# Filler matmuls on TensorE at the start of attention, at its end and at the start of the experts phase, to keep the array clock up

A Trainium2 kernel in raw Bass, reviewed for correctness before it was run.

## The reference

~~~python
import numpy as np
import jax
import jax.numpy as jnp
def _softmax(x, axis=-1):
    return jax.nn.softmax(x, axis=axis)
def _gelu(x):
    return jax.nn.gelu(x, approximate=True)
def _silu(x):
    return jax.nn.silu(x)
def _sigmoid(x):
    return jax.nn.sigmoid(x)
def _layernorm(x, axis=-1, eps=1e-05):
    m = jnp.mean(x, axis=axis, keepdims=True)
    v = jnp.var(x, axis=axis, keepdims=True)
    return (x - m) / jnp.sqrt(v + eps)
def _scatter_add(tgt, idx, src, axis=0):
    return tgt.at[idx].add(src)
def _segment_sum(src, seg, n):
    return jax.ops.segment_sum(src, seg, n)
kernel_name = 'mk_seq_postln_d1_jaxref_r4_5e6651'
def setup_inputs(seed: int=0):
    np.random.seed(seed)
    _w = jnp.asarray
    def _L0_attn_setup():
        import math
        import jax, jax.numpy as jnp
        import numpy as np
        B, S, DIM, HEADS = (1, 512, 256, 16)
        HEAD_DIM = DIM // HEADS
        key = jax.random.key(seed)
        ks = jax.random.split(key, 6)
        scale = DIM ** (-0.5)
        x = jax.random.normal(ks[0], (B, S, DIM), jnp.float32)
        wq = jax.random.normal(ks[1], (DIM, DIM), jnp.float32) * scale
        wk = jax.random.normal(ks[2], (DIM, DIM), jnp.float32) * scale
        wv = jax.random.normal(ks[3], (DIM, DIM), jnp.float32) * scale
        wo = jax.random.normal(ks[4], (DIM, DIM), jnp.float32) * scale
        pope_bias = -jax.random.uniform(ks[5], (HEADS, HEAD_DIM), jnp.float32) * 3.0
        return {'x': x, 'wq': wq, 'wk': wk, 'wv': wv, 'wo': wo, 'pope_bias': pope_bias}
    _L0_attn_in = _L0_attn_setup()
    def _L0_ffn_setup():
        import math
        import jax, jax.numpy as jnp
        import numpy as np
        D_MODEL = 256
        D_HIDDEN = 1024
        N_EXPERTS = 8
        TOP_K = 2
        CAPACITY_FACTOR = 1.25
        key = jax.random.key(seed)
        ks = jax.random.split(key, 8)
        s = 0.02
        x = jax.random.normal(ks[0], (4, 512, D_MODEL), dtype=jnp.float32)
        router_w = jax.random.normal(ks[1], (D_MODEL, N_EXPERTS), dtype=jnp.float32) * s
        router_b = jnp.zeros((N_EXPERTS,), dtype=jnp.float32)
        w1 = jax.random.normal(ks[2], (N_EXPERTS, D_MODEL, D_HIDDEN), dtype=jnp.float32) * s
        b1 = jnp.zeros((N_EXPERTS, D_HIDDEN), dtype=jnp.float32)
        w2 = jax.random.normal(ks[3], (N_EXPERTS, D_HIDDEN, D_MODEL), dtype=jnp.float32) * s
        b2 = jnp.zeros((N_EXPERTS, D_MODEL), dtype=jnp.float32)
        return {'x': x, 'router_w': router_w, 'router_b': router_b, 'w1': w1, 'b1': b1, 'w2': w2, 'b2': b2}
    _L0_ffn_in = _L0_ffn_setup()
    _d = {'L0_attn_x': _L0_attn_in['x'], 'L0_attn_wq': _L0_attn_in['wq'], 'L0_attn_wk': _L0_attn_in['wk'], 'L0_attn_wv': _L0_attn_in['wv'], 'L0_attn_wo': _L0_attn_in['wo'], 'L0_attn_pope_bias': _L0_attn_in['pope_bias'], 'L0_ffn_router_w': _L0_ffn_in['router_w'], 'L0_ffn_router_b': _L0_ffn_in['router_b'], 'L0_ffn_w1': _L0_ffn_in['w1'], 'L0_ffn_b1': _L0_ffn_in['b1'], 'L0_ffn_w2': _L0_ffn_in['w2'], 'L0_ffn_b2': _L0_ffn_in['b2']}
    _x0 = _d['L0_attn_x']
    _d['L0_attn_x'] = jax.random.normal(jax.random.fold_in(jax.random.key(seed), 1), (4, 1024, 256), dtype=_x0.dtype)
    del _x0
    return _d
def reference(L0_attn_x, L0_attn_wq, L0_attn_wk, L0_attn_wv, L0_attn_wo, L0_attn_pope_bias, L0_ffn_router_w, L0_ffn_router_b, L0_ffn_w1, L0_ffn_b1, L0_ffn_w2, L0_ffn_b2):
    def _L0_attn_ref(x, wq, wk, wv, wo, pope_bias):
        import math
        import jax, jax.numpy as jnp
        import numpy as np
        B, S, DIM, HEADS = (1, 512, 256, 16)
        HEAD_DIM = DIM // HEADS
        B_, S_, C = x.shape
        H = HEADS
        D = C // H
        q = jnp.einsum('bsc,oc->bso', x, wq).reshape(B_, S_, H, D).transpose(0, 2, 1, 3)
        k = jnp.einsum('bsc,oc->bso', x, wk).reshape(B_, S_, H, D).transpose(0, 2, 1, 3)
        v = jnp.einsum('bsc,oc->bso', x, wv).reshape(B_, S_, H, D).transpose(0, 2, 1, 3)
        inv_freqs = 10000.0 ** (-(jnp.arange(D, dtype=jnp.float32) / D))
        pos = jnp.arange(S_, dtype=jnp.float32)
        freqs = pos[:, None] * inv_freqs[None, :]
        bias = jnp.clip(pope_bias, -2.0 * math.pi, 0.0)
        freqs_with_bias = freqs[None, :, :] + bias[:, None, :]
        q_mag = jax.nn.softplus(q)
        k_mag = jax.nn.softplus(k)
        qp = freqs[None, None, :, :]
        kp = freqs_with_bias[None, :, :, :]
        q_embed = jnp.stack([q_mag * jnp.cos(qp), q_mag * jnp.sin(qp)], axis=-1).reshape(B_, H, S_, 2 * D)
        k_embed = jnp.stack([k_mag * jnp.cos(kp), k_mag * jnp.sin(kp)], axis=-1).reshape(B_, H, S_, 2 * D)
        scores = jnp.einsum('bhsd,bhtd->bhst', q_embed, k_embed) / D ** 0.5
        attn = jax.nn.softmax(scores, axis=-1)
        out = jnp.einsum('bhst,bhtd->bhsd', attn, v)
        out = out.transpose(0, 2, 1, 3).reshape(B_, S_, C)
        return jnp.einsum('bsc,oc->bso', out, wo)
    def _L0_ffn_ref(x, router_w, router_b, w1, b1, w2, b2):
        import math
        import jax, jax.numpy as jnp
        import numpy as np
        D_MODEL = 256
        D_HIDDEN = 1024
        N_EXPERTS = 8
        TOP_K = 2
        CAPACITY_FACTOR = 1.25
        B, T, D = x.shape
        N = B * T
        E = N_EXPERTS
        capacity = max(1, math.ceil(N / E * CAPACITY_FACTOR))
        x_flat = x.reshape(N, D)
        logits = x_flat.astype(jnp.float32) @ router_w + router_b
        gates = jax.nn.softmax(logits, axis=-1)
        _, topk_idx = jax.lax.top_k(gates, TOP_K)
        expert_mask = jax.nn.one_hot(topk_idx, E, dtype=jnp.int32).sum(1)
        pos = jnp.cumsum(expert_mask, axis=0) - 1
        expert_mask = expert_mask * (pos < capacity)
        valid = expert_mask > 0
        pos_c = jnp.where(valid, pos, capacity)
        e_idx = jnp.broadcast_to(jnp.arange(E), (N, E))
        dispatched = x_flat[:, None, :] * valid[:, :, None].astype(x.dtype)
        buf = jnp.zeros((E, capacity + 1, D), x.dtype).at[e_idx.ravel(), pos_c.ravel()].add(dispatched.reshape(N * E, D))
        buf = buf[:, :capacity]
        h = jax.nn.gelu(jnp.einsum('ecd,edh->ech', buf, w1) + b1[:, None, :], approximate=False)
        out = jnp.einsum('ech,ehd->ecd', h, w2) + b2[:, None, :]
        pos_g = jnp.minimum(pos_c, capacity - 1)
        gathered = out[e_idx, pos_g]
        weights = (gates * valid).astype(x.dtype)
        y = jnp.einsum('ned,ne->nd', gathered, weights)
        return y.reshape(B, T, D)
    x = L0_attn_x
    x = _layernorm(x + _L0_attn_ref(x, L0_attn_wq, L0_attn_wk, L0_attn_wv, L0_attn_wo, L0_attn_pope_bias), axis=-1)
    x = _layernorm(x + _L0_ffn_ref(x, L0_ffn_router_w, L0_ffn_router_b, L0_ffn_w1, L0_ffn_b1, L0_ffn_w2, L0_ffn_b2), axis=-1)
    return x
_drawn_inputs = setup_inputs
def setup_inputs(seed=0):
    import zlib
    import numpy as np
    out = dict(_drawn_inputs(seed))
    spreads = {'L0_ffn_router_b': (0.0, 0.473), 'L0_ffn_b1': (0.0, 0.8), 'L0_ffn_b2': (0.0, 0.4)}
    factors = {}
    for name, (base, spread) in spreads.items():
        noise = np.random.default_rng([zlib.crc32(name.encode()), seed]).standard_normal(out[name].shape)
        drawn = base * np.exp(spread * noise) if base else spread * noise
        out[name] = jnp.asarray(drawn.astype(out[name].dtype))
    for name, factor in factors.items():
        out[name] = (out[name] * factor).astype(out[name].dtype)
    return out
~~~

## The kernel before

This version passed the check below.

Parts that the change does not touch are left out, as marked.

~~~python
from contextlib import ExitStack
import concourse.bass as bass
from concourse import mybir
F32 = mybir.dt.float32
F32R = mybir.dt.float32r
BF16 = mybir.dt.bfloat16
I32 = mybir.dt.int32
ALU = mybir.AluOpType
ACT = mybir.ActivationFunctionType
AX = mybir.AxisListType
P = 128
BATCH, SEQ, DIM, HEADS = 4, 1024, 256, 16
HD = DIM // HEADS
EXPERTS, HIDDEN = 8, 1024
TOKENS = BATCH * SEQ
CAP = -(-TOKENS * 5 // (EXPERTS * 4))
SLOTS = EXPERTS * CAP
EPS = 1e-5
PI = 3.1415927410125732
KC = DIM // P
TB = SEQ // P
GH = 4
GROUPS = HEADS // GH
HALF = SEQ // 2
STEPS = 2 * TB
NG = BATCH * GROUPS
NSTEP = NG * STEPS
ROWS = 2 * HD
TERMS = ((0, 0), (0, 1), (1, 0))
BOUND = 60.0
ST = CAP // P
HK = HIDDEN // P
CH = CAP // 2
GATES = DIM
TOKEN = DIM + EXPERTS
WIDE = TOKEN + 1
OOB = 2 * SLOTS
# ... lines 38 to 86 left out
UNITS = [(b, 0, TB) for b in range(BATCH - 1)] + [(BATCH - 1, 0, TB // 2), (BATCH - 1, TB // 2, TB)]
ORDER = [(blk // 2, blk % 2) for blk in range(2 * NG - 4)] + [(NG - 2, 0), (NG - 1, 0), (NG - 2, 1), (NG - 1, 1)]
LOOP = dict(project=(10, 12, 16, 18), rstd=19, norm=21, pairs=(22, 25, 27, 30), turn=(24, 26, 28, 31),
            router=(25, 27, 29, 32), exp=33, top=35, place=40)
TAIL = [LOOP] * (BATCH - 1) + [
    dict(project=(-10, -9, -7, -6), rstd=-4, norm=-4, pairs=(-4, -3), exp=-3, top=-3, place=-2),
    dict(place=1)]
def build(nc, x_d, xT_d, wq_d, wk_d, wv_d, wo_d, bias_d, wr_d, br_d, w1_d, b1_d, w2_d, b2_d,
# ... lines 95 to 103 left out
    split_d = nc.dram_tensor("split_scratch", (2, BATCH, 2, HEADS, 2 * HD, SEQ), F32).ap()
    disp_d = nc.dram_tensor("dispatched", (SLOTS, WIDE), F32).ap()
    sum_d = nc.dram_tensor("sum_scratch", (TOKENS + CAP, DIM), F32).ap()
    with ExitStack() as both:
        sb2 = lambda name, shape, dt=F32: both.enter_context(nc.sbuf_tensor(name, shape, dt))
# ... lines 109 to 113 left out
        attention(nc, jobs, soft_at, number, first, last, x_d, xT_d, wq_d, wk_d, wv_d, wo_d, bias_d, wr_d,
                  br_d, trig_d, ident_d, tri_d, blocks_d, rev_d, base_d, blank_d, number_d, wop_d, woz_d, w1_d,
                  w2_d, split_d, disp_d, sum_d, ident, areas)
        experts(nc, w1_d, b1_d, w2_d, b2_d, tile_d, disp_d, sum_d, ident, areas, out)
def weight_views(areas):
    area_k, area_q, area_s = areas
# ... lines 120 to 124 left out
def attention(nc, jobs, soft_at, number, first, last, x_d, xT_d, wq_d, wk_d, wv_d, wo_d, bias_d, wr_d, br_d,
              trig_d, ident_d, tri_d, blocks_d, rev_d, base_d, blank_d, number_d, wop_d, woz_d, w1_d, w2_d,
              split_d, disp_d, sum_d, ident, areas):
    with ExitStack() as ctx:
        sb = lambda name, shape, dt=F32: ctx.enter_context(nc.sbuf_tensor(name, shape, dt))
        sem = lambda name: ctx.enter_context(nc.semaphore(name))
# ... lines 131 to 143 left out
        blocks = sb("blocks", [P, P], BF16)
        square = sb("square", [P, 4, HALF], BF16)
        rev = sb("rev", [P, TB, EXPERTS])
        slot_base = sb("slot_base", [P, TB, EXPERTS])
        blank = sb("blank", [P, WIDE])
        token_no = sb("token_no", [P, BATCH * TB])
        ang = sb("ang", [P, 6, KC])
        xT = sb("xT", [P, KC, SEQ])[:]
# ... lines 152 to 160 left out
        qst, kst = [[stack[:, qk] for stack in stacks] for qk in range(2)]
        row_ones = sb("row_ones", [P, P], F32R)
        row_maxs = [sb(f"row_max{i}", [P, SEQ], F32R) for i in range(2)]
        val = [sb(f"val{i}", [P, TB, HEADS, HD + 1]) for i in range(2)]
        NPB, NSB = 4, 3
# ... lines 166 to 184 left out
        spsum = [ctx.enter_context(nc.psum_tensor(f"spsum{i}", [P, 2, HALF], F32)) for i in range(NSB)]
        opsum = ctx.enter_context(nc.psum_tensor("opsum", [P, HALF], F32))
        misc = ctx.enter_context(nc.psum_tensor("misc", [P, HALF], F32))
        s_bias, s_krow = sem("s_bias"), sem("s_krow")
        s_wqk, s_trig, s_wv = sem("s_wqk"), sem("s_trig"), sem("s_wv")
        s_setup, s_sums = sem("s_setup"), sem("s_sums")
# ... lines 191 to 208 left out
        s_logit, s_gexp, s_mask, s_idx = sem("s_logit"), sem("s_gexp"), sem("s_mask"), sem("s_idx")
        s_scat, s_x1d, s_x1l = sem("s_scat"), sem("s_x1d"), sem("s_x1d_last")
        g_full, g_free, g_row = sem("s_gen_full"), sem("s_gen_free"), sem("s_gen_row")
        GEN = 2 * GH * TB
        NCONST = 9
        block = ctx.enter_context(nc.Block(no_gpsimd_drain=True))
        early = sum(len(jobs.get(s, ())) for s in range(first, 0))
        late = sum(len(jobs.get(s, ())) for s in range(first, NSTEP + 1))
        banks = [misc, *(b[:, 0, :] for b in spsum)]
        def bank(job):
            n = number[job]
            if n < early:
                return banks[n % len(banks)]
            return banks[(n - late) % len(banks)] if n >= late else misc
        def last_bank(t):
            n = t - TB // 2
            return spsum[(2, 0)[n // 2]][:, n % 2, :]
        def jobs_at(s):
            return jobs.get(s, ())
# ... lines 228 to 276 left out
        def _(sp):
# ... lines 278 to 286 left out
            sp.dma_start(br[:], br_d.to_broadcast((P, EXPERTS))).then_inc(s_const, 16)
            sp.dma_start(ident[:], ident_d).then_inc(s_const, 16)
            sp.dma_start(tri_f[:], tri_d).then_inc(s_const, 16)
            sp.dma_start(blocks_f[:], blocks_d).then_inc(s_const, 16)
# ... lines 291 to 355 left out
            for grp in range(NG):
# ... lines 357 to 364 left out
                if 1 <= grp < NG - 2:
                    fill(grp + 1)
                if grp % GROUPS == 0 and b < BATCH - 1:
                    sp.wait_ge(s_full, number["qk", 2 * b + 1, 3] + 1)
                    sp.dma_start(xT, xT_d[b + 1]).then_inc(s_xT, 16)
                if grp % GROUPS == 1 and b:
                    if b >= 2:
                        sp.wait_ge(s_scat, 16 * 2 * TB * (b - 1))
                        sp.wait_ge(s_x1d, 16 * (b - 1))
                    sp.dma_start(ress[b % 2][:, :, 0:DIM], x_d[b]).then_inc(s_res, 16)
# ... lines 375 to 379 left out
            for u in range(len(UNITS)):
                if UNITS[u][0] == BATCH - 1:
                    write_x1(sp, u, s_x1l)
            sp.wait_ge(s_x1l, 16 * (len(UNITS) - BATCH + 1))
        @block.gpsimd
        def _(pool):
            pool.memset(row_ones[:].bitcast(F32), 1.0).then_inc(s_krow, 1)
            def clear_slots():
                pool.wait_ge(s_blank, 16)
# ... lines 389 to 394 left out
            def split_rest(c, i):
# ... lines 396 to 400 left out
                if c:
                    pool.tensor_tensor(square[:, i], raw[:], raw[:], ALU.mult).then_inc(s_square, 1)
                pool.wait_ge(s_hi, u + 1)
                pool.tensor_tensor(split[u % 2][:, 1], embs[u % 2][:], split[u % 2][:, 0].bitcast(F32),
# ... lines 405 to 407 left out
            def save(u):
                if UNITS[u][0] < BATCH - 1:
                    write_x1(pool, u, s_x1d)
                pool.wait_ge(s_x1, rows_ready[u + 1])
                pool.wait_ge(s_idx, 2 * u + (2 if UNITS[u][0] < BATCH - 1 else 1))
                pool.wait_ge(s_zero, 32)
            def scatter(u, tiles):
                last, res = UNITS[u][0] == BATCH - 1, ress[UNITS[u][0] % 2]
                for k, t in ([(k, t) for k in range(2) for t in tiles] if last else
                             [(k, t) for t in tiles for k in range(2)]):
                    if last and k and t == tiles[0]:
                        pool.wait_ge(s_idx, 2 * u + 2)
                    pool.indirect_dma_start(
                        disp_d, bass.IndirectOffsetOnAxis(ap=scatter_idx[:, k, t:t + 1], axis=0),
                        res[:, t, :], None, bounds_check=SLOTS - 1,
                        oob_is_err=False).then_inc(s_scat, 16)
            def normalise(blk):
                if blk:
# ... lines 426 to 428 left out
            for s in range(first, last + 1):
# ... lines 430 to 435 left out
                for u, (b, t0, t1) in enumerate(UNITS):
                    t = s - (STEPS * GROUPS * (b + 1) + TAIL[u]["place"])
                    if t == 0:
                        save(u)
                    if b < BATCH - 1 and t % 2 == 0 and t0 <= t // 2 < t1:
                        scatter(u, (t // 2,))
                    elif b == BATCH - 1 and t == 0:
                        scatter(u, range(t0, t1))
            pool.wait_ge(s_scat, 16 * 2 * TB * BATCH)
            pool.wait_ge(s_x1d, 16 * (BATCH - 1))
        @block.scalar
        def _(act):
# ... lines 448 to 455 left out
            def softplus(u):
                soft = softs[u % 2]
                if u < 4:
                    act.wait_ge(s_full, number["qk", 0, u] + 1)
                    if u >= 2:
                        act.wait_ge(s_raw, u - 1)
                    chained(act.activation(soft[:], bank(("qk", 0, u))[:], ACT.Abs))
                else:
                    act.wait_ge(s_abs, u - 3)
                chained(act.activation(soft[:], soft[:], ACT.Exp, scale=-1.0 if u < 4 else 1.0))
                act.activation(soft[:], soft[:], ACT.Ln, bias=1.0).then_inc(s_soft, 1)
            def first_square(u):
                act.wait_ge(s_raw, u + 1)
                act.activation(square[:, u], raws[u % 2][:], ACT.Square).then_inc(s_square, 1)
            def rstd_guess(u):
                _, t0, t1 = UNITS[u]
# ... lines 472 to 485 left out
            for s in range(first, last + 1):
                if 0 <= s < NSTEP:
                    for u in (2 * s, 2 * s + 1):
                        act.wait_ge(s_score, u + 1)
                        if u >= NPB:
                            act.wait_ge(s_pv, (u - NPB) // 2 + 1)
                        act.activation(prob[u % NPB][:], spsum[u % NSB][:].rearrange("p a n -> p (a n)"),
                                       ACT.Exp, scale=HD ** -0.5).then_inc(s_exp, 1)
                for u in softplus_at(s):
# ... lines 495 to 507 left out
            for t in range(TB // 2, TB):
                ins = act.activation(ress[(BATCH - 1) % 2][:, t, 0:DIM], last_bank(t)[:, 0:DIM], ACT.Identity,
                                     bias=rs[:, 7, t:t + 1], scale=lnt[:, 4, t:t + 1])
            ins.then_inc(s_x1, 1)
            gates_exp(u)
        @block.tensor
        def _(pe):
# ... lines 515 to 522 left out
            def run(job):
                kind, c, i = (*job, 0)[:3]
                misc = bank(job)
                begin(job)
                if kind == "qk":
# ... lines 528 to 542 left out
                elif kind == "norms":
                    pe.wait_ge(s_setup, 1)
                    pe.wait_ge(s_square, 4 * c + 4)
                    for j in range(4):
                        ins = pe.matmul(misc[32 * j:32 * (j + 1), :], blocks[:, 0:P:4], square[:, j],
                                        start=True, stop=True)
                elif kind == "count":
                    pe.wait_ge(s_top, c + 1)
                    ins = pe.matmul(misc[0:1, 0:P], tops[:], ident[:], start=True, stop=True)
                elif kind == "project":
                    b, _, t1 = UNITS[c]
# ... lines 554 to 560 left out
                elif kind == "means":
                    pe.wait_ge(s_const, 16 * NCONST)
                    pe.wait_ge(s_krow, 1)
                    for k in range(KC):
                        ins = pe.matmul(misc[:, 0:EXPERTS], row_ones[:].bitcast(F32), wr[:, k, :],
                                        start=k == 0, stop=k == KC - 1)
                elif kind == "fold":
# ... lines 568 to 580 left out
                elif kind == "turn":
                    pe.wait_ge(s_x1, rows_ready[c] + i - UNITS[c][1] // 2 + 1)
                    for t in range(2):
                        for k in range(KC):
                            ins = pe.transpose(misc[:, P * (KC * t + k):P * (KC * t + k + 1)],
                                               ress[UNITS[c][0] % 2][:, 2 * i + t, P * k:P * (k + 1)],
                                               ident[:])
                elif kind == "router":
                    pe.wait_ge(s_free, number["turn", c, i] + 1)
# ... lines 590 to 593 left out
                elif kind == "place":
                    pe.wait_ge(s_mask, c + 1)
                    _, t0, t1 = UNITS[c]
                    pos = misc[:, 0:(t1 - t0) * EXPERTS].rearrange("p (t e) -> p t e", e=EXPERTS)
                    pe.matmul(pos, tri[:], mask[:, t0:t1], start=True, stop=False)
                    for t in range(t0, t1 - 1):
                        pe.matmul(pos[:, t - t0 + 1:, :], ones[:],
                                  mask[:, t:t + 1, :].to_broadcast((P, t1 - 1 - t, EXPERTS)),
                                  start=False, stop=False)
                    ins = pe.matmul(pos, ones[:],
                                    before[:].unsqueeze(1).to_broadcast((P, t1 - t0, EXPERTS)),
                                    start=False, stop=True)
                ins.then_inc(s_full, 1)
            def group(grp, shifted):
# ... lines 608 to 639 left out
            def aside(grp):
                with nc.body(f"shifted{grp}", parent=branched[grp], valid_engines=[pe.engine]):
                    group(grp, True)
                    pe.br(f"joined{grp}")
            def row_maxima(grp, s0):
# ... lines 645 to 660 left out
                pe.wait_ge(g_free, base + GEN + 1)
                pe.transpose(misc[0:GH * TB, 0:P], gneg[:], ident[:]).then_inc(g_full, 1)
                pe.wait_ge(g_row, 16 * GH * (grp + 1))
                pe.wait_ge(s_krow, 1)
            def scores(s, shifted):
                (grp, qh), kt = ORDER[s // TB], s % TB
                par = grp % 2
                cols = slice(HALF * qh, HALF * (qh + 1))
                for i, (a, b) in enumerate(TERMS):
                    for j in range(GH):
                        rows, u = slice(ROWS * j, ROWS * (j + 1)), 2 * s + j // 2
                        if i == 0 and j % 2 == 0 and u >= NSB:
                            pe.wait_ge(s_exp, u - NSB + 1)
                        ins = pe.matmul(spsum[u % NSB][:, j % 2, :], kst[par][rows, a, P * kt:P * (kt + 1)],
                                        qst[par][rows, b, cols], start=i == 0,
                                        stop=i == 2 and not shifted)
                        if i == 2 and not shifted and j % 2 == 1:
                            ins.then_inc(s_score, 1)
                if shifted:
                    for j in range(GH):
                        u = 2 * s + j // 2
                        ins = pe.matmul(spsum[u % NSB][:, j % 2, :], row_ones[ROWS * j:ROWS * j + 1],
                                        row_maxs[par][ROWS * j:ROWS * j + 1, cols], start=False, stop=True)
                        if j % 2 == 1:
                            ins.then_inc(s_score, 1)
            def values(s):
                (grp, _), kt = ORDER[s // TB], s % TB
                b, h0 = grp // GROUPS, GH * (grp % GROUPS)
                if s % (STEPS * GROUPS) == 0:
                    pe.wait_ge(s_free, number["v", b, 3] + 1)
                pe.wait_ge(s_exp, 2 * s + 2)
                if kt == 0 and s >= TB:
                    pe.wait_ge(s_ofree, s // TB)
                for j in range(GH):
                    ins = pe.matmul(opsum[32 * j:32 * j + HD + 1, :], val[b % 2][:, kt, h0 + j, :],
                                    prob[(2 * s + j // 2) % NPB][:, HALF * (j % 2):HALF * (j % 2 + 1)],
                                    start=kt == 0, stop=kt == TB - 1)
                ins.then_inc(s_pv, 1)
            def last_tokens(t):
                tok = slice(P * t, P * (t + 1))
                for k in range(KC):
                    pe.matmul(last_bank(t)[:, 0:TOKEN], xT[:, k, tok], unit[:, k, :], start=k == 0, stop=False)
            def last_heads(t):
                if t > TB // 2:
                    last_tokens(t)
                pe.wait_ge(s_aT, 16 * GH * (2 * NG - 1))
                tok = slice(P * t, P * (t + 1))
                pe.matmul(last_bank(t)[:, 0:TOKEN], aTs[1][:, 0, tok], woT[:, 0, :], start=False, stop=False)
                pe.matmul(last_bank(t)[:, 0:TOKEN], aTs[1][0:P // 2, 1, tok], woT[0:P // 2, 1, :],
                          start=False, stop=False)
            def last_group(t):
                n = t - TB // 2
                pe.wait_ge(s_norm, 2 * NG + n // 2)
                pe.matmul(last_bank(t)[:, 0:TOKEN], onorm[:, P * n:P * (n + 1)], woz[:], start=False, stop=True
                          ).then_inc(s_last, 1)
            for s in range(first, last + 1):
                if s == 0:
                    pe.wait_ge(s_free, early)
                if 0 <= s < NSTEP:
                    if s % STEPS == 0 and s < NSTEP - STEPS:
                        if s:
                            filled(pe, s // STEPS)
                        else:
                            pe.wait_ge(s_half, 64)
                        choose(s // STEPS)
                    continue
                if s == NSTEP:
                    last_tokens(TB // 2)
                    values(s - 1)
                    for t in range(TB // 2, TB - 1):
                        last_heads(t)
                    for t in range(TB // 2, TB - 2):
                        last_group(t)
                    last_heads(TB - 1)
                    for t in range(TB - 2, TB):
                        last_group(t)
                for job in jobs_at(s):
                    run(job)
            pe.br("attention_done")
            for grp in range(NG - 1):
                aside(grp)
            nc.switch_bb("attention_done")
        @block.vector
        def _(dve):
            links = [0]
            def link(ins):
                links[0] += 1
                ins.then_inc(s_chain, 1)
                dve.wait_ge(s_chain, links[0])
            counts = {}
            def tell(ins, s):
                counts[s.name] = counts.get(s.name, 0) + 1
                ins.then_inc(s, 1)
                dve.wait_ge(s, counts[s.name])
            link(dve.memset(opsum[:], 0.0))
            dve.wait_ge(s_bias, 16)
            link(dve.tensor_scalar(ang[:, 1, :], ang[:, 0, :], -2 * PI, 0.0, ALU.max, ALU.min))
            link(dve.tensor_scalar(ang[:, 1, :], ang[:, 1, :], PI, None, ALU.add))
            link(dve.scalar_tensor_tensor(ang[:, 2, :], ang[:, 1, :], -1.0, ang[:, 1, :], ALU.mult, ALU.min))
            tell(dve.tensor_scalar(ang[:, 2, :], ang[:, 2, :], PI / 2, None, ALU.add), s_angle)
            def key_angles(ct):
                if ct == 0:
                    dve.wait_ge(s_sin, 1)
                    dve.wait_ge(s_trig, 16)
                    link(dve.tensor_scalar(ang[:, 5, :], ang[:, 3, :], -1.0, None, ALU.mult))
                    link(dve.tensor_scalar(ang[:, 4, :], ang[:, 4, :], -1.0, None, ALU.mult))
                cosb, sinb, nsinb = ang[:, 4, ct:ct + 1], ang[:, 5, ct:ct + 1], ang[:, 3, ct:ct + 1]
                link(dve.tensor_scalar(ktrig[:, ct, 0, :], qtrig[:, 1, :], nsinb, None, ALU.mult))
                link(dve.scalar_tensor_tensor(ktrig[:, ct, 0, :], qtrig[:, 0, :], cosb,
                                              ktrig[:, ct, 0, :], ALU.mult, ALU.add))
                link(dve.tensor_scalar(ktrig[:, ct, 1, :], qtrig[:, 0, :], sinb, None, ALU.mult))
                link(dve.scalar_tensor_tensor(ktrig[:, ct, 1, :], qtrig[:, 1, :], cosb,
                                              ktrig[:, ct, 1, :], ALU.mult, ALU.add))
            def set_up():
                for i in range(2):
                    link(dve.memset(val[i][:, :, :, HD:HD + 1], 1.0))
                link(dve.memset(ones[:], 1.0))
                link(dve.memset(before[:], 0.0))
# ... lines 779 to 781 left out
                for k in range(KC):
                    link(dve.tensor_copy(unit[:, k, P * k:P * (k + 1)], ident[:]))
                tell(dve.tensor_copy(blocks[:], blocks_f[:]), s_setup)
            def split_unit(c, i):
# ... lines 786 to 789 left out
                if c == 0:
                    if u >= 2:
                        dve.wait_ge(s_square, u - 1)
                    tell(dve.scalar_tensor_tensor(raw[:], bank(("qk", 0, i))[:], 0.0, soft[:], ALU.max, ALU.add),
                         s_raw)
                    dve.sem_inc(s_free, 1)
# ... lines 796 to 807 left out
            def read_out(job):
                kind, c, i = (*job, 0)[:3]
                if kind == "qk" and c == 0:
                    return
                misc = bank(job)
                dve.wait_ge(s_full, number[job] + 1)
                if kind == "qk":
# ... lines 815 to 823 left out
                elif kind == "norms":
                    tell(dve.tensor_reduce(tops[:], misc[:], AX.X, ALU.max), s_top)
                    tell(dve.memset(pairs[:], 0.0), s_free)
                elif kind == "count":
                    tell(dve.tensor_copy(pairs[:], misc[0:1, 0:P]), s_free)
                    top, row = pairs[:, 0:P // 2], pairs[:, P // 2:]
# ... lines 830 to 855 left out
                elif kind == "tile":
                    b, t0, t1 = UNITS[c]
                    res = ress[b % 2]
                    if i == t0:
                        dve.wait_ge(s_res, 16 * BATCH)
                    link(dve.tensor_copy(rt[:, 2, i], misc[:, DIM:TOKEN]))
                    tell(dve.tensor_tensor(res[:, i, 0:DIM], misc[:, 0:DIM], res[:, i, 0:DIM], ALU.add), s_free)
# ... lines 863 to 901 left out
            def last_unit():
                u = len(UNITS) - 1
                b, t0, t1 = UNITS[u]
                T = slice(t0, t1)
# ... lines 906 to 918 left out
            def norm(u):
# ... lines 920 to 923 left out
                newton(dve, link, lnt[:, :, t0:t1])
                if UNITS[u][0] == BATCH - 1:
                    logits(t0, t1)
            def norm_pair(u, i):
# ... lines 928 to 951 left out
            def slots(u, pos):
# ... lines 953 to 962 left out
                if t0 == 0 and b:
                    dve.wait_ge(s_scat, 16 * 2 * TB * b)
                for k in range(2):
                    link(dve.tensor_tensor(rt[:, 10 + k, T], rt[:, 4 + k, T], rt[:, 9, T], ALU.mult))
# ... lines 967 to 983 left out
            def general_maxima(grp):
                dve.wait_ge(s_flag, grp // 2 + 1)
                flag = dve.value_load(flags[0:1, grp // 2:grp // 2 + 1], min_val=0, max_val=P)
                with dve.If(flag > 0):
# ... lines 988 to 992 left out
                    dve.tensor_reduce(gneg[:], gmax[:].rearrange("p (m h) -> p m h", h=2), AX.X, ALU.max,
                                      negate=True).then_inc(g_free, 1)
                    dve.wait_ge(g_full, full + GEN + 1)
                    dve.tensor_copy(grow[:], misc[0:GH * TB, 0:P]).then_inc(g_free, 1)
                    dve.wait_ge(g_free, free + GEN + 2)
                with dve.Else():
                    dve.sem_inc(g_free, GEN + 2)
            for s in range(first, last + 1):
                if 0 < s < NSTEP and s % TB == 0:
                    read_outputs(s // TB - 1)
                if s == NSTEP:
                    last_outputs()
                    last_unit()
                if 0 <= s < NSTEP - STEPS and s % STEPS == 0:
                    general_maxima(s // STEPS)
                if s == NSTEP - 2 * STEPS:
                    general_maxima(NG - 1)
                for job in jobs_at(s):
                    read_out(job)
                for u in splits_at(s):
                    split_unit(u // 4, u % 4)
                if s == first + 1:
                    key_angles(0)
                if s == first + 3:
                    set_up()
                if s == 3:
                    key_angles(1)
                for part in range(2):
                    if sums_at(s, part) is not None:
                        sums(part)
                if (u := tail_at(s, "norm")) is not None:
                    norm(u)
                for u, i in pairs_at(s):
                    norm_pair(u, i)
                if (u := tail_at(s, "top")) is not None:
                    top_two(u)
            for n, (raw_w, parts_w) in enumerate(((raw1, w1s), (raw2, w2s))):
                dve.wait_ge(s_whi, n + 1)
                rows = raw_w.shape[1] // 2
                for part in (slice(0, rows), slice(rows, 2 * rows)):
                    dve.tensor_tensor(parts_w[:, 1, part], raw_w[:, part], parts_w[:, 0, part].bitcast(F32),
                                      ALU.subtract)
def newton(dve, link, lnt):
    link(dve.tensor_tensor(lnt[:, 3, :], lnt[:, 2, :], lnt[:, 2, :], ALU.mult))
    link(dve.tensor_tensor(lnt[:, 3, :], lnt[:, 3, :], lnt[:, 0, :], ALU.mult))
    link(dve.tensor_scalar(lnt[:, 3, :], lnt[:, 3, :], -0.5, 1.5, ALU.mult, ALU.add))
    link(dve.tensor_tensor(lnt[:, 4, :], lnt[:, 2, :], lnt[:, 3, :], ALU.mult))
def experts(nc, w1_d, b1_d, w2_d, b2_d, tile_d, disp_d, sum_d, ident, areas, out):
    with ExitStack() as ctx:
        sb = lambda name, shape, dt=F32: ctx.enter_context(nc.sbuf_tensor(name, shape, dt))
        sem = lambda name: ctx.enter_context(nc.semaphore(name))
        raw1, raw2, w1s_0, w2s_0 = weight_views(areas)
        w1s = [w1s_0, sb("w1s", [P, 2, KC, HIDDEN], F32R)[:]]
        w2s = [w2s_0, sb("w2s", [P, 2, HK, DIM], F32R)[:]]
        b1 = sb("b1", [P, EXPERTS, HK])
        b2 = sb("b2", [P, EXPERTS, DIM])
        tile_no = sb("tile_no", [P, ST])
        both_rows = sb("rows", [P, 2 * ST * WIDE])
        rows = [both_rows[:, ST * WIDE * i:ST * WIDE * (i + 1)].rearrange("p (t d) -> p t d", t=ST)
                for i in range(2)]
        gate = [sb(f"gate{i}", [P, ST]) for i in range(2)]
        extra = sb("extra", [P, ST])
        add_idx = [sb(f"add_idx{i}", [P, ST], I32) for i in range(2)]
        xe = [sb(f"xe{i}", [P, 2, KC, CAP], F32R) for i in range(2)]
        NH = 3
        hraw = [sb(f"hraw{i}", [P, CAP]) for i in range(NH)]
        hid = sb("hid", [P, 2 * HK * CAP], F32R)
        hids = hid[:].rearrange("p (s k n) -> p s k n", s=2, k=HK)
        biased = [sb(f"biased{i}", [P, DIM]) for i in range(2)]
        eo = [sb(f"eo{i}", [P, ST, DIM]) for i in range(2)]
        area_k = areas[0]
        half = KC * SEQ
        y = [area_k[:, half * i:half * (i + 1)].rearrange("p (t d) -> p t d", t=TB) for i in range(2)]
        y += [b2[:].rearrange("p e d -> p (e d)")[:, 0:TB * DIM].rearrange("p (t d) -> p t d", t=TB),
              both_rows[:, 0:TB * DIM].rearrange("p (t d) -> p t d", t=TB)]
        stats = [sb(f"stats2_{i}", [P, TB, 6]) for i in range(2)]
        mv = sb("mv2", [P, BATCH, TB, 2])
        lnt = [sb(f"lnt2_{b}", [P, 6, TB]) for b in range(BATCH)]
        CHUNKS = [(0, 0, TB // 2), (0, TB // 2, TB)]
        CHUNKS += [(b, 0, TB) for b in range(1, BATCH - 1)]
        CHUNKS += [(BATCH - 1, 0, TB // 2), (BATCH - 1, TB // 2, TB)]
        def share(n, eighths):
            _, t0, t1 = CHUNKS[n]
            return range(*(t0 + (t1 - t0) * i // 8 for i in eighths))
        POOL_SHARE, ACT_SHARE = (0, 3), (3, 8)
        hp = [ctx.enter_context(nc.psum_tensor(f"hp{i}", [P, 2, HALF], F32)) for i in range(2)]
        yp = [ctx.enter_context(nc.psum_tensor(f"yp{i}", [P, HALF], F32)) for i in range(2)]
        tp = [ctx.enter_context(nc.psum_tensor(f"tp{i}", [P, HALF], F32)) for i in range(2)]
# ... lines 1081 to 1095 left out
        TURNS = ((0,), (1,), (2,), (3,), (4,))
# ... lines 1097 to 1125 left out
                             ).then_inc(s_load[n], 16)
            for n, (b, t0, t1) in enumerate(CHUNKS):
                sp.wait_ge(s_donea, n + 1)
                sp.wait_ge(s_donep, n + 1)
                sp.dma_start(out[b, P * t0:P * t1].rearrange("(p t) d -> p t d", p=P),
                             y[b][:, t0:t1, :]).then_inc(s_out, 16)
            sp.wait_ge(s_out, 16 * len(CHUNKS))
        @block.gpsimd
        def _(pool):
            for e in range(EXPERTS):
                pool.wait_ge(s_index, e + 1)
                if e:
                    pool.wait_ge(s_add, 16 * ST * e)
                for t in range(ST):
                    pool.wait_ge(s_eo, ST * e + t + 1)
                    pool.indirect_dma_start(
                        sum_d, bass.IndirectOffsetOnAxis(ap=add_idx[e % 2][:, t:t + 1], axis=0),
                        eo[e % 2][:, t, :], None, bounds_check=TOKENS + CAP - 1,
                        compute_op=ALU.add).then_inc(s_add, 16)
            for n, (b, _, _) in enumerate(CHUNKS):
                pool.wait_ge(s_shift, n + 1)
                for t in share(n, POOL_SHARE):
                    ins = pool.tensor_scalar(y[b][:, t, :], y[b][:, t, :], lnt[b][:, 4, t:t + 1],
                                             lnt[b][:, 5, t:t + 1], ALU.mult, ALU.add)
                ins.then_inc(s_donep, 1)
        @block.tensor
        def _(pe):
            def turn(e, t):
                n = ST * e + t
                if e:
                    pe.wait_ge(s_rows[e % 2], 16 * ((e + 1) // 2))
                else:
                    pe.wait_ge(s_first[t], 16)
                if n >= 2:
                    pe.wait_ge(s_turned, n - 1)
                for k in range(KC):
                    ins = pe.transpose(tp[n % 2][:, P * k:P * (k + 1)],
                                       rows[e % 2][:, t, P * k:P * (k + 1)], ident[:])
                ins.then_inc(s_turn, 1)
            for t in range(ST):
                turn(0, t)
            for e in range(EXPERTS):
                if e:
                    pe.wait_ge(s_w1lo, KC * e)
                for m in range(HK):
                    n = HK * e + m
                    if n >= 2:
                        pe.wait_ge(s_gelu, n - 1)
                    for h in range(2):
                        if m == 0:
                            pe.wait_ge(s_turned, ST * e + -(-CH * (h + 1) // P))
                        for k in range(KC):
                            for i, (a, b) in enumerate(TERMS):
                                ins = pe.matmul(hp[n % 2][:, h, 0:CH],
                                                w1s[e % 2][:, b, k, P * m:P * (m + 1)],
                                                xe[e % 2][:, a, k, CH * h:CH * (h + 1)],
                                                start=k == 0 and i == 0, stop=k == KC - 1 and i == 2)
                    ins.then_inc(s_h, 1)
                if e:
                    pe.wait_ge(s_w2lo, KC * e)
                for t in range(ST):
                    if e + 1 < EXPERTS:
                        for tt in TURNS[t]:
                            turn(e + 1, tt)
                    n = ST * e + t
                    if n >= 2:
                        pe.wait_ge(s_biased, n - 1)
                    for m in range(HK):
                        if t == 0:
                            pe.wait_ge(s_hid, HK * e + m + 1)
                        for i, (a, b) in enumerate(TERMS):
                            ins = pe.matmul(yp[n % 2][:, 0:DIM], hids[:, a, m, P * t:P * (t + 1)],
                                            w2s[e % 2][:, b, m, :], start=m == 0 and i == 0,
                                            stop=m == HK - 1 and i == 2)
                    ins.then_inc(s_y, 1)
        @block.scalar
        def _(act):
            def first_half(e):
                act.wait_ge(s_w1, 16 * e)
# ... lines 1205 to 1253 left out
        def _(dve):
# ... lines 1255 to 1298 left out
            for e in range(EXPERTS):
# ... lines 1300 to 1310 left out
                for t in range(ST):
# ... lines 1312 to 1317 left out
                    if n >= 2:
                        dve.wait_ge(s_eo, n - 1)
                    dve.tensor_tensor(biased[n % 2][:], yp[n % 2][:, 0:DIM], b2[:, e, :], ALU.add
                                      ).then_inc(s_biased, 1)
            def variances(n):
# ... lines 1323 to 1344 left out
def kernel(L0_attn_x, L0_attn_wq, L0_attn_wk, L0_attn_wv, L0_attn_wo, L0_attn_pope_bias,
# ... lines 1346 to 1361 left out
    arrays = {
        "x": np.ascontiguousarray(x.reshape(BATCH, TB, P, DIM).transpose(0, 2, 1, 3)),
        "xT": np.ascontiguousarray(x.reshape(BATCH, SEQ, KC, P).transpose(0, 3, 2, 1)),
        "wq": parts(np.asarray(L0_attn_wq).T),
        "wk": parts(np.asarray(L0_attn_wk).T),
# ... lines 1367 to 1375 left out
        "trig": np.ascontiguousarray(np.tile(trig, (P // HD, 1, 1))),
        "ident": np.eye(P, dtype=np.float32),
        "tri": np.triu(np.ones((P, P), np.float32)),
        "blocks": np.kron(np.eye(P // HD, dtype=np.float32), np.ones((HD, HD), np.float32)),
        "rev": np.tile(EXPERTS - e, (P, TB)).astype(np.float32),
        "base": np.tile(e * CAP - 1, (P, TB)).astype(np.float32),
        "blank": np.pad(TOKENS + np.arange(P, dtype=np.float32)[:, None], ((0, 0), (TOKEN, 0))),
        "number": np.arange(TOKENS, dtype=np.float32).reshape(BATCH * TB, P).T.copy(),
        "wop": np.concatenate([parts(np.asarray(L0_attn_wo)), parts(last.T)], axis=2),
        "woz": last,
        "tile": np.tile(P * np.arange(ST, dtype=np.float32), (P, 1)),
    }
    nc = bacc.Bacc("TRN2", target_bir_lowering=False, num_devices=1)
    args = [nc.dram_tensor(f"in_{n}", a.shape, mybir.dt.from_np(a.dtype), kind="ExternalInput").ap()
            for n, a in arrays.items()]
    out = nc.dram_tensor("out", (BATCH, SEQ, DIM), F32, kind="ExternalOutput").ap()
# ... lines 1392 to 1395 left out
~~~

## The change

The change keeps TensorE busy at three places where it would otherwise wait, so that its clock gate is already open when real matmuls begin. A helper `idle_products` multiplies a square SBUF tile by itself into a PSUM bank that is unused at that moment, and the result is discarded. One burst runs before the attention steps, one runs while the last token scatters drain, and one runs before the first expert's transposes. The second burst is timed by the scatter semaphore so that it falls close to the hand-over to the experts.

~~~diff
--- before.py
+++ after.py
@@ -712,8 +712,10 @@
                 n = t - TB // 2
                 pe.wait_ge(s_norm, 2 * NG + n // 2)
                 pe.matmul(last_bank(t)[:, 0:TOKEN], onorm[:, P * n:P * (n + 1)], woz[:], start=False, stop=True
                           ).then_inc(s_last, 1)
+            pe.wait_ge(s_krow, 1)
+            idle_products(pe, spsum[2][:, 1][:, 0:P], row_ones[:].bitcast(F32), 14)
             for s in range(first, last + 1):
                 if s == 0:
                     pe.wait_ge(s_free, early)
                 if 0 <= s < NSTEP:
@@ -735,8 +737,10 @@
                     for t in range(TB - 2, TB):
                         last_group(t)
                 for job in jobs_at(s):
                     run(job)
+            pe.wait_ge(s_scat, 16 * (2 * TB * BATCH - 3))
+            idle_products(pe, spsum[1][:, 0, 0:P], ident, 12)
             pe.br("attention_done")
             for grp in range(NG - 1):
                 aside(grp)
             nc.switch_bb("attention_done")
@@ -1031,8 +1035,11 @@
                 rows = raw_w.shape[1] // 2
                 for part in (slice(0, rows), slice(rows, 2 * rows)):
                     dve.tensor_tensor(parts_w[:, 1, part], raw_w[:, part], parts_w[:, 0, part].bitcast(F32),
                                       ALU.subtract)
+def idle_products(pe, bank, square, count):
+    for _ in range(count):
+        pe.matmul(bank, square[:], square[:], start=True, stop=True)
 def newton(dve, link, lnt):
     link(dve.tensor_tensor(lnt[:, 3, :], lnt[:, 2, :], lnt[:, 2, :], ALU.mult))
     link(dve.tensor_tensor(lnt[:, 3, :], lnt[:, 3, :], lnt[:, 0, :], ALU.mult))
     link(dve.tensor_scalar(lnt[:, 3, :], lnt[:, 3, :], -0.5, 1.5, ALU.mult, ALU.add))
@@ -1161,8 +1168,9 @@
                 for k in range(KC):
                     ins = pe.transpose(tp[n % 2][:, P * k:P * (k + 1)],
                                        rows[e % 2][:, t, P * k:P * (k + 1)], ident[:])
                 ins.then_inc(s_turn, 1)
+            idle_products(pe, yp[1][:, 0:P], ident, 8)
             for t in range(ST):
                 turn(0, t)
             for e in range(EXPERTS):
                 if e:
~~~

## The check

The check is the build for the chip, then a run in the instruction-level simulator with its race detector on. The run must end, and the outputs must be finite and agree with the reference within bounds. The ways it can end:

A. it passes
B. a data race: two accesses to the same memory (SBUF, PSUM or DRAM) that nothing orders, a PSUM bank conflict among them
C. a semaphore race: a wait that different increments can meet, or an increment or clear that is not ordered with a wait and can change what the wait sees
D. deadlock or hang: instructions wait on each other for ever, whether the build finds the cycle, the simulator stops, or the run times out
E. NaN or inf turns up in an output or on the way
F. wrong values: finite, but they differ from the reference by more than the check allows
G. a read of memory that was never written or still holds another tile's data, or an access out of bounds
H. the build refuses the kernel: no space, an operand or instruction that the hardware rules do not allow, or a check of the builder such as low-precision accumulation
I. the chip stops the program with an error

## The review, before the run

The filler results are never read. The risks are therefore bank reuse, operand readiness, and the two added waits.

**First burst, `spsum[2][:, 1][:, 0:P]`.**
- Early jobs use `banks = [misc, *(b[:, 0, :] for b in spsum)]`, which is half 0 only, so half 1 is free.
- Its first real writer is `scores` at u = 2, also on PE, in program order and with `start=i == 0`.
- ACT reads that bank only after `s_score`. DVE's opening memset touches `opsum`, a different bank.
- `row_ones` is filled by Pool's first instruction, which raises `s_krow`, and PE now waits `s_krow >= 1`. Nothing blocks Pool before that, so there is no cycle.
- The F32 bitcast of `row_ones` is already a matmul operand in "means". All values are finite.

**Second burst, `spsum[1][:, 0, 0:P]`.**
- NSTEP is 256, so the last score units are 510 and 511, and 511 % 3 = 1. ACT's read of `spsum[1]` ends with `s_exp` = 512, and `values(255)` waits `2 * s + 2` = 512.
- `last_bank` uses only `spsum[2]` and `spsum[0]`. The one visible job after NSTEP is the last unit's "place", with n = `late`, so it lands in `misc`.
- The bank is free without help from the new wait. `ident` was loaded and used long before.

**Third burst, `yp[1][:, 0:P]`.**
- It follows the end of the attention block. The first real write is expert 0, t = 1, on PE with `start=True`.
- DVE reads only after `s_y`. `ident` belongs to the outer stack, so it is still live.

**Deadlock.** Every PE job precedes the `s_scat` wait in PE order. Pool's scatters need `s_x1`, `s_idx` and `s_zero`, none of which needs PE past that point. Pool itself waits for all 64 scatters, so 61 are reached.

**The `s_scat` wait deserves the least trust.** The line is `pe.wait_ge(s_scat, 16 * (2 * TB * BATCH - 3))`, which is 16 × 61 = 976 of 1024.
- Each scatter is a separate indirect DMA adding 16 to the same semaphore.
- Units 0 to 2 give 48 scatters, or 768. `slots` for unit 3 waits for exactly that: `dve.wait_ge(s_scat, 16 * 2 * TB * b)` with b = 3.
- Unit 4 has t0 = 4, so `if t0 == 0 and b` adds no wait between units 3 and 4.
- Pool can therefore have 8 + 8 = 16 scatters outstanding, worth 256 increments. The PE wait needs 208 of those, and any mixture can supply them.
- Three scatters may be wholly missing, or many partly finished. No particular set of DMAs is proved complete.

The Trainium skill's page "DMA: Bandwidth & Descriptors" says that DMAs on one queue do not complete in order. It adds that an intermediate count on a semaphore shared by DMAs in flight does not tell which data has landed.

The visible older waits avoid this. `s_scat` is awaited at whole-batch totals, with the next batch's scatters held back by the DVE wait. `s_const` and `s_add` are awaited at full counts. `s_first[t]` and `s_load[n]` get a semaphore per transfer.

No data depends on the new wait, so values would stay right. A detector that requires a wait to have one definite set of increments would still reject it. It would pass if the detector treats Pool's queue as finishing in order.

**Numerics and build.** The fp32 128×128 by 128×128 shape fits one bank. Each product has `start=True, stop=True`, and every later accumulation on these banks starts afresh. Indexing such as `ident[:]` and `square[:]` on an access pattern is ordinary.

Chances: A 0.33, B 0.05, C 0.56, D 0.02, E 0.005, F 0.01, G 0.01, H 0.01, I 0.005.

Forecast: C

## The result

The version failed with a semaphore race.

~~~text
SemaphoreRace: PE (I-8858) waits for semaphore $157 s_scat >= 976, which can be met by Pool (I-1261) (incremented it to 784), Pool (I-1264) (incremented it to 800), Pool (I-1267) (incremented it to 816), Pool (I-1270) (incremented it to 832), Pool (I-1274) (incremented it to 848), Pool (I-1277) (incremented it to 864), Pool (I-1280) (incremented it to 880), Pool (I-1283) (incremented it to 896), Pool (I-1289) (incremented it to 912), Pool (I-1292) (incremented it to 928), Pool (I-1295) (incremented it to 944), Pool (I-1298) (incremented it to 960), Pool (I-1302) (incremented it to 976) and also by Pool (I-1270) (incremented it to 832), Pool (I-1274) (incremented it to 848), Pool (I-1277) (incremented it to 864), Pool (I-1280) (incremented it to 880), Pool (I-1283) (incremented it to 896), Pool (I-1289) (incremented it to 912), Pool (I-1292) (incremented it to 928), Pool (I-1295) (incremented it to 944), Pool (I-1298) (incremented it to 960), Pool (I-1302) (incremented it to 976), Pool (I-1305) (incremented it to 992), Pool (I-1308) (incremented it to 1008), Pool (I-1311) (incremented it to 1024): on hardware the wait may pass after either.
~~~

## The repair

A later version passed the same check. Against the failing version:

~~~diff
--- before.py
+++ after.py
@@ -732,20 +732,20 @@
                     for t in range(TB // 2, TB - 1):
                         last_heads(t)
                     for t in range(TB // 2, TB - 2):
                         last_group(t)
                     last_heads(TB - 1)
                     for t in range(TB - 2, TB):
                         last_group(t)
                 for job in jobs_at(s):
                     run(job)
-            pe.wait_ge(s_scat, 16 * (2 * TB * BATCH - 3))
-            idle_products(pe, spsum[1][:, 0, 0:P], ident, 12)
+            pe.wait_ge(s_idx, 2 * len(UNITS))
+            idle_products(pe, spsum[1][:, 0, 0:P], ident, 36)
             pe.br("attention_done")
             for grp in range(NG - 1):
                 aside(grp)
             nc.switch_bb("attention_done")
         @block.vector
         def _(dve):
             links = [0]
             def link(ins):
                 links[0] += 1
~~~

## Why

**The fault.** It is one line at the end of PE's attention stream:

`pe.wait_ge(s_scat, 16 * (2 * TB * BATCH - 3))`

With TB = 8 and BATCH = 4 the bound is 16 × 61 = 976, and the semaphore ends at 16 × 64 = 1024. Every scatter is its own DMA that adds 16 to that one semaphore (`oob_is_err=False).then_inc(s_scat, 16)`).

**How many scatters can be open.**
- `UNITS` holds three whole batches (units 0 to 2) and two halves of the last batch (units 3 and 4).
- Units 0 to 2 issue 16 scatters each, which is 48 scatters and a count of 768.
- Before the slots of unit 3 are made, DVE waits for exactly that: `dve.wait_ge(s_scat, 16 * 2 * TB * b)` with b = 3.
- Pool's scatters of unit 3 wait for `s_idx`, so the first 48 are complete before number 49 is issued. This agrees with the tool's lists, neither of which has an increment below 784.
- Unit 4 has t0 = 4, so the guard `if t0 == 0 and b` adds no wait between units 3 and 4. Their 8 + 8 scatters can all be in flight together.

**The arithmetic of the message.** From 768 the wait needs (976 − 768) / 16 = 13 more scatters, out of 16. Nothing says which 13.
- The tool's first set runs from 784 to 976, the first thirteen.
- Its second set runs from 832 to 1024, the last thirteen, without the three at 784, 800 and 816.

Both reach the bound, so the wait does not stand for one definite set of increments.

**The repair.** The line that cures it is `pe.wait_ge(s_idx, 2 * len(UNITS))`, which takes the place of the wait on `s_scat`. There are five units, so the bound is 10. Pool's own waits show the scale: for the last unit, `pool.wait_ge(s_idx, 2 * u + 2)` is also 10. On that evidence 10 is the final count, so every increment is needed and only one set can meet the wait. PE then no longer waits on a partial count of DMAs in flight.

This is a cure, and no needed order is lost. In the attention block PE did not use the scattered rows after its old wait, and the experts' transposes wait for their own loads (`s_first`, `s_rows`). Pool still waits for the full count with `pool.wait_ge(s_scat, 16 * 2 * TB * BATCH)`. The bank the filler writes was freed earlier, through `s_exp`.

**What has nothing to do with it.** The filler count went from 12 to 36. The new wait opens once the scatter indices are ready, before the last scatters land, so a longer burst fits the aim of bridging the gap. That is a reading of the code and no timing is shown. The first and third bursts stay as they were and pass in the repaired version.

**Not settled.** The lines that increment `s_idx` are left out, so their number and order are inferred from Pool's waits and from the passing run. A wait for the full 1024 should also leave only one set, but that was not run. No run shows whether the fillers save time.

## On a chip

Probably no wrong values on a chip: the wait could pass with any of the last sixteen scatters unfinished, but in the attention block PE issues only discarded matmuls after it, into a bank already freed through `s_exp`, and Pool still waits for all 64 scatters. This rests on the code and on the Trainium skill's page "DMA: Bandwidth & Descriptors", by which a partial count on a semaphore shared by DMAs in flight does not tell which data has landed. The failing version was not run on a chip.

## The review in hindsight

The review forecast C and named the line that failed. The deciding step was to count the scatters that can be in flight at the wait, where a look at values and banks alone would have passed the change. It found that the DVE wait closes off the first 768, and that "Unit 4 has t0 = 4, so `if t0 == 0 and b` adds no wait between units 3 and 4". That left 16 open DMAs for 13 needed, the thirteen-entry sets the tool prints.

It also separated harm from legality. It saw that no data depends on the wait, and did not take that as a reason to pass it.

The one soft spot is the 0.33 left on A, for a detector that "treats Pool's queue as finishing in order". The tool allows the last three scatters to finish ahead of the first three of unit 3, so it does not assume that order. The DMA page the review had already cited says the same of the hardware.

## What to carry to other kernels

When a wait is added on a semaphore that several DMAs raise, count how many of them can be in flight at once and whether the bound needs all of them. A bound short of the full total, such as "all but three", can be met by different sets where a DMA it leaves out may finish before one it counts, and is then a race even if nothing reads the data. To time filler work, look for a bound that needs every increment that can have been made by then, such as a full count, and check separately that the memory the filler writes is free and its operands are ready. A wait used only for timing must obey the same rule as one that guards data.
